# A change to a kernel

A Trainium2 kernel in raw Bass for eight cores. Each change is traced through the code before it is run; then its result is given, and at the end why.

## The inputs

From the reference program:

~~~python
kernel_name = 'mk_sandwich_d1_jaxref_4096_1839da'
def setup_inputs(seed: int = 0):
    np.random.seed(seed)
    _w = jnp.asarray
    def _L0_attn_setup():
        import math
        import jax, jax.numpy as jnp
        import numpy as np
        NUM_HEADS = 32
        HIDDEN = 4096
        HEAD_DIM = HIDDEN // NUM_HEADS
        NEG_INF = -1e+30
        def _alibi_slopes(n: int) -> jnp.ndarray:
            cp2 = 2 ** math.floor(math.log2(n))
            base = 2.0 ** (-2.0 ** (-(math.log2(cp2) - 3)))
            slopes = base ** np.arange(1, cp2 + 1, dtype=np.float64)
            if cp2 != n:
                extra_base = 2.0 ** (-2.0 ** (-(math.log2(2 * cp2) - 3)))
                rem = min(cp2, n - cp2)
                extra = extra_base ** np.arange(1, 1 + 2 * rem, 2, dtype=np.float64)
                slopes = np.concatenate([slopes, extra])
            return jnp.asarray(slopes, dtype=jnp.float32)
        key = jax.random.key(seed)
        k1, k2, k3 = jax.random.split(key, 3)
        B, S = (2, 2048)
        hidden_states = jax.random.normal(k1, (B, S, HIDDEN), dtype=jnp.float32)
        Wqkv = jax.random.normal(k2, (HIDDEN, NUM_HEADS * HEAD_DIM + 2 * HEAD_DIM), dtype=jnp.float32) * 0.02
        Wo = jax.random.normal(k3, (HIDDEN, HIDDEN), dtype=jnp.float32) * 0.02
        return {'hidden_states': hidden_states, 'Wqkv': Wqkv, 'Wo': Wo}
    _L0_attn_in = _L0_attn_setup()
    def _L0_ffn_setup():
        import jax, jax.numpy as jnp
        import numpy as np
        import math
        D = 4096
        TOKENS = (4, 2048)
        P = 0.8
        def conn_dense(kernel, x):
            w = jnp.where(kernel, jnp.asarray(1.0, x.dtype), jnp.asarray(-1.0, x.dtype))
            return x @ w
        def ei_dense(x, kernel, scale, p):
            in_dim = x.shape[-1]
            ne = round(in_dim * p)
            x_exc = x[..., :ne]
            x_inh = x[..., ne:]
            xx = jnp.concatenate([x_exc, -p / (1.0 - p) * x_inh], axis=-1)
            return scale * conn_dense(kernel, xx)
        key = jax.random.key(seed)
        ks = jax.random.split(key, 4)
        x = jax.random.normal(ks[0], (*TOKENS, D), dtype=jnp.float32)
        k0 = jax.random.bernoulli(ks[1], 0.5, (D, D))
        k1 = jax.random.bernoulli(ks[2], 0.5, (D, D))
        k2 = jax.random.bernoulli(ks[3], 0.5, (D, D))
        s = jnp.asarray(1.0 / math.sqrt(D), dtype=jnp.float32)
        return {'x': x, 'k0': k0, 's0': s, 'k1': k1, 's1': s, 'k2': k2, 's2': s}
    _L0_ffn_in = _L0_ffn_setup()
    _d = {
        "L0_attn_hidden_states": _L0_attn_in["hidden_states"],
        "L0_attn_Wqkv": _L0_attn_in["Wqkv"],
        "L0_attn_Wo": _L0_attn_in["Wo"],
        "L0_ffn_k0": _L0_ffn_in["k0"],
        "L0_ffn_s0": _L0_ffn_in["s0"],
        "L0_ffn_k1": _L0_ffn_in["k1"],
        "L0_ffn_s1": _L0_ffn_in["s1"],
        "L0_ffn_k2": _L0_ffn_in["k2"],
        "L0_ffn_s2": _L0_ffn_in["s2"],
    }
    _x0 = _d["L0_attn_hidden_states"]
    _d["L0_attn_hidden_states"] = jax.random.normal(jax.random.fold_in(jax.random.key(seed), 1), (8, 2048, 4096), dtype=_x0.dtype)
    del _x0
    return _d
~~~

## The kernel

This version passes the check below. Parts that the changes do not touch are left out, as marked.

~~~python
import functools
import math
import contextlib
import numpy as np
import ml_dtypes
import concourse.bass as bass
import concourse.mybir as mybir
from concourse.bass_utils import run_bass_kernel_spmd
F32 = mybir.dt.float32
BF16 = mybir.dt.bfloat16
U8 = mybir.dt.uint8
AF = mybir.ActivationFunctionType
ALU = mybir.AluOpType
D = 4096
S = 2048
NH = 32
HD = 128
NE = 3277
TB = 512
NB = 4
EPS = 1e-5
SCALE = float(np.float32(HD ** -0.5))
NEG = -1e30
EI = -4.0
NS = 4
S0, S1 = 2, 3
PV0 = 4
VW = 132
T0 = 6
def _slopes():
    base = 2.0 ** (-2.0 ** (-(math.log2(32) - 3)))
    return [float(np.float32(base ** (h + 1))) for h in range(NH)]
SLOPES = _slopes()
def _tier(h):
    if h < 4:
        return 64
    if h < 8:
        return 128
    if h < 12:
        return 256
    return 512
def _subtiles(h, qq, kt):
    qs = max(0, kt * 128 - qq * 512)
    T = _tier(h)
    qg0 = qq * 512 + qs
    qg_end = (qq + 1) * 512
    subs = []
    q = qg0
    while q < qg_end:
        q_hi = min(qg_end, (q // T + 1) * T)
        subs.append((q - qg0, q_hi - q, kt * 128 - (q_hi - 1)))
        q = q_hi
    return qs, 512 - qs, subs
def _plan_ebias():
    cols = {}
    for h in range(NH):
        for qq in range(4):
            for kt in range(4 * qq + 4):
                for _, _, delta in _subtiles(h, qq, kt)[2]:
                    cols.setdefault((h, delta), len(cols))
    tab = np.zeros((128, max(1, len(cols))), dtype=np.float32)
    p = np.arange(128, dtype=np.float64)
    for (h, delta), c in cols.items():
        tab[:, c] = (SLOPES[h] * (p + delta)).astype(np.float32)
    return cols, tab
EB_COLS, EB_TAB = _plan_ebias()
ORDER = [("qkv", 0), ("wo", 0),
         ("qkv", 1), ("f1", 0), ("f2", 0), ("f3", 0), ("wo", 1),
         ("qkv", 2), ("f1", 1), ("f2", 1), ("f3", 1), ("wo", 2),
         ("qkv", 3), ("f1", 2), ("f2", 2), ("wo", 3), ("f3", 2),
         ("f1", 3), ("f2", 3), ("f3a", 3), ("f3b", 3)]
LN_AT = {("wo", 0): [(0, 1)], ("qkv", 1): [(1, 0)], ("wo", 1): [(0, 2)],
         ("qkv", 2): [(1, 1)], ("wo", 2): [(0, 3)], ("qkv", 3): [(1, 2)],
         ("f3", 2): [(1, 3)]}
LN2_AT = {("wo", 1): 0, ("wo", 2): 1, ("f1", 3): 2}
ATT_AT = {("f1", 0): 1, ("f1", 1): 2, ("f1", 2): 3}
QKV_ORDER = [32, 33] + list(range(32))
NTILES = {"qkv": 34, "wo": 32, "f1": 32, "f2": 32, "f3": 32, "f3a": 32, "f3b": 32}
LAYER = {"f1": 0, "f2": 1, "f3": 2, "f3a": 2, "f3b": 2}
ROWS = {"f3a": (0, 1), "f3b": (2, 3)}
def rows_of(stage):
    return ROWS.get(stage[0], (0, 1, 2, 3))
BASE, AFFB, EVAB, EVDB = {}, {}, {}, {}
_n = _a = _ea = _ed = 0
for _st in ORDER:
    BASE[_st], AFFB[_st], EVAB[_st], EVDB[_st] = _n, _a, _ea, _ed
    _n += NTILES[_st[0]]
    _a += 32 if _st[0] in LAYER else 0
    if _st[0] == "qkv":
        _ea += 34
    elif _st[0] not in ("f1", "f2"):
        _ea += 8 * len(rows_of(_st))
    _ed += 32 if _st[0] in ("f1", "f2") else 0
NT_ALL = _n
LNI = {(0, 0): 0}
# ... lines 96 to 98 left out
XUSE = []
# ... lines 100 to 104 left out
XI = {use: n for n, use in enumerate(XUSE)}
N1 = {use: n for n, use in enumerate([x for x in XUSE if x[0] == 1])}
N2 = {use: n for n, use in enumerate([x for x in XUSE if x[0] == 2])}
RQ = {}
for _tl in range(4):
    RQ["x", 0, 0, _tl] = len(RQ)
for _st in ORDER:
    if _st[0] == "qkv" and _st[1] > 0:
        RQ["y", _st[1] - 1] = len(RQ)
    if _st == ("f3", 2):
# ... lines 115 to 121 left out
RQ["f", 3, 1] = len(RQ)
def att_steps(i):
    return [(h, kt) for h in range(NH) for kt in range(4 * i + 4)]
def step_weight(i, h, kt):
    qs, wd, subs = _subtiles(h, i, kt)
    return max(wd + 140 * len(subs), 652)
@functools.lru_cache(None)
def att_due(i):
    steps, turn, move = {}, {}, {}
    n = len(att_steps(i))
    cost = [step_weight(i, h, kt) for h, kt in att_steps(i)] + [652, 652]
    for j in range(n + 2):
        if i == 0:
            at = 16 * (4 + j // 4) + 4 * (j % 4) + 1
        else:
            at = 1002 * sum(cost[:j]) // sum(cost)
        steps.setdefault((at // 16, at % 16), []).append(j)
        h = head_end(i, j - 2)
        if h is not None:
            m = at + 4
            while m % 16 not in (6, 7, 8, 9):
                m += 1
            turn.setdefault((m // 16, m % 16), []).append(h)
            move.setdefault((m // 16, m % 16 + 2), []).append(h)
    return steps, turn, move
def head_end(i, j):
    steps = att_steps(i)
    if 0 <= j < len(steps) and steps[j][1] == 4 * i + 3:
        return steps[j][0]
    return None
LATE0 = {123: (29, 0), 127: (30, 1), 130: (31, T0)}
NO_ATT = ({}, {}, {})
ATT_BASE = {}
_j = 0
for _i in range(4):
    ATT_BASE[_i] = _j
    _j += len(att_steps(_i))
def diag_count(i):
    return sum(NH * 4 for _ in range(i))
def t_slots(stage):
    if stage in LN2_AT:
        return [5 + 4 * tl for tl in range(4)], [3 + 4 * tl for tl in range(4)]
    if stage[0] == "qkv" and stage[1] > 1:
        return [9 + 6 * tl for tl in range(4)], [7 + 6 * tl for tl in range(4)]
    return [6 + 6 * tl for tl in range(4)], [4 + 6 * tl for tl in range(4)]
def build_program():
    nc = bass.Bass("TRN2", target_bir_lowering=False)
    x_h = nc.dram_tensor("x", [S, D], F32, kind="ExternalInput").ap()
    wq_h = nc.dram_tensor("wq", [34, 128, D], F32, kind="ExternalInput").ap()
    wo_h = nc.dram_tensor("wo", [32, 128, D], F32, kind="ExternalInput").ap()
    k_h = [nc.dram_tensor(f"k{n}", [32, 128, D], U8, kind="ExternalInput").ap()
           for n in range(3)]
    sv_h = nc.dram_tensor("svals", [1, 4], F32, kind="ExternalInput").ap()
    id_h = nc.dram_tensor("ident", [128, 128], BF16, kind="ExternalInput").ap()
    onr_h = nc.dram_tensor("onesrow", [1, 128], F32, kind="ExternalInput").ap()
    tri_h = nc.dram_tensor("tri", [128, 128], F32, kind="ExternalInput").ap()
    cs_h = nc.dram_tensor("cs", [128, 1], F32, kind="ExternalInput").ap()
    eb_h = nc.dram_tensor("ebias", [128, EB_TAB.shape[1]], F32,
                          kind="ExternalInput").ap()
    x1_h = nc.dram_tensor("x1sp", [S, D], F32, kind="Internal").ap()
    wqb_h = nc.dram_tensor("wqb", [34, 128, D], BF16, kind="Internal").ap()
    wob_h = nc.dram_tensor("wob", [32, 128, D], BF16, kind="Internal").ap()
    out_h = nc.dram_tensor("out", [S, D], F32, kind="ExternalOutput").ap()
    ctx = contextlib.ExitStack()
    def sbt(name, shape, dt):
        return ctx.enter_context(nc.sbuf_tensor(name, shape, dt))
    Xb = sbt("Xb", [128, 32 * TB], BF16)
    Qb = sbt("Qb", [128, 32 * TB], BF16)
    Ub = sbt("Ub", [128, 32 * TB], BF16)
    Vx = sbt("Vx", [128, 32 * TB], BF16)
    KT = sbt("KT", [128, S], BF16)
    Vb = sbt("Vb", [128, 16, VW], BF16)
    wst = sbt("wst", [128, NS, D], BF16)
    xf = sbt("xf", [128, D], F32)
    zn = sbt("zn", [128, D], BF16)
    PT = sbt("PT", [128, 4, TB], BF16)
    At = sbt("At", [128, 2, 4, 128], BF16)
    rc = sbt("rc", [128, 4], F32)
    eb = sbt("eb_sb", [128, EB_TAB.shape[1]], F32)
    idt = sbt("idt", [128, 128], BF16)
    onr = sbt("onr", [1, 128], F32)
    tri = sbt("tri_sb", [128, 128], F32)
    cs = sbt("cs_sb", [128, 1], F32)
    sv1 = sbt("sv1", [1, 4], F32)
    svec = sbt("svec", [128, 12], F32)
    cst = sbt("cst", [128, 2], F32)
    bnx = sbt("bnx", [128, 2, 8, 6], F32)
    mvx = sbt("mvx", [128, 2, 2], F32)
    lnx = sbt("lnx", [128, 2, 4], F32)
    rsx = sbt("rsx", [128, 2], F32)
    bny = sbt("bny", [128, 4, 8, 6], F32)
    mvy = sbt("mvy", [128, 4, 2], F32)
    rsy = sbt("rsy", [128, 4], F32)
    c1 = sbt("c1", [128, 4, 4], F32)
    bnf = sbt("bnf", [128, 4, 8, 6], F32)
    mvf = sbt("mvf", [128, 4, 2], F32)
    rsf = sbt("rsf", [128, 4], F32)
    cc = sbt("cc", [128, 4], F32)
    cm = sbt("cm", [128, 4], F32)
    pb = [ctx.enter_context(nc.psum_tensor(f"pb{n}", [128, 512], F32))
          for n in range(8)]
    pt = {n: pb[n].ap().bitcast(BF16).rearrange("p (c n) -> p c n", n=128)
          for n in (0, 1, T0, T0 + 1)}
    def sem(name):
        return ctx.enter_context(nc.semaphore(name))
    sCon = sem("sCon")
    sIni = sem("sIni")
    sSv = sem("sSv")
    sX0 = [sem(f"sX0_{n}") for n in range(4)]
    sX3 = [sem(f"sX3_{n}") for n in range(4)]
    sR3 = sem("sR3")
    sO3 = sem("sO3")
    sOUT3 = sem("sOUT3")
    sW = [sem(f"sW{n}") for n in range(NS)]
    sCvt = sem("sCvt")
    sAff = sem("sAff")
    sTile = sem("sTile")
    sEvA = sem("sEvA")
    sEvD = sem("sEvD")
    sST = sem("sST")
    sMSK = sem("sMSK")
    sEXP = sem("sEXP")
    sPV = sem("sPV")
    sNM = sem("sNM")
    sAT = sem("sAT")
    sATe = sem("sATe")
    sMv = sem("sMv")
    sRs = sem("sRs")
    sZN = sem("sZN")
    sTr = sem("sTr")
    sTev = sem("sTev")
    sXL = [sem("sXL0"), sem("sXL1")]
    sX1 = sem("sX1")
    sX1S = [sem("sX1S0"), sem("sX1S1")]
    sO2 = sem("sO2")
    sOUT = [sem("sOUT0"), sem("sOUT1")]
    def fm(buf, c):
        return buf[:, c * TB:(c + 1) * TB]
    def tm(buf, tl, lo, hi):
        return buf[:, tl * D + lo:tl * D + hi]
    def t_dst(buf, r, tl):
        return buf[:, :].rearrange("p (c n) -> p c n", n=TB)[
            :, r * 8:r * 8 + 8, tl * 128:(tl + 1) * 128]
    def rows32(lo, hi, tl):
        half = (lo, hi)[tl // 2].ap().bitcast(F32)
        return half[:, (tl % 2) * D:(tl % 2 + 1) * D]
    LN_DST = {0: Vx, 1: Xb}
    def ln_dst(kind, i):
        return Qb if (kind, i) == (1, 3) else LN_DST[kind]
    class Once:
        def __init__(self, e):
            self.e = e
            self.seen = {}
        def wait_ge(self, s, v):
            if v > self.seen.get(id(s), 0):
                self.seen[id(s)] = v
                self.e.wait_ge(s, v)
    with ctx:
        with nc.Block() as blk:
            @blk.gpsimd
            def _(gp):
                ncvt = nf = 0
                for stage in ORDER:
                    kind, i = stage
                    if stage == ("wo", 1):
                        gp.wait_ge(sCvt, 16 * 66)
                    for p in range(NTILES[kind]):
                        n = BASE[stage] + p
                        if kind == "qkv":
                            src = (wq_h if i < 2 else wqb_h)[QKV_ORDER[p]]
                        elif kind == "wo":
                            src = (wo_h if i < 1 else wob_h)[p]
                        else:
                            src = k_h[LAYER[kind]][p]
                        if n in (0, 2):
                            gp.wait_ge(sX0[n + 1], 32)
                        if n >= NS:
                            gp.wait_ge(sTile, n - NS + 1)
                        gp.dma_start(out=wst[:, n % NS, :], in_=src
                                     ).then_inc(sW[n % NS], 16)
                        if kind in LAYER and i == 0:
                            nf += 1
                            if ncvt < nf * 66 // 96:
                                if ncvt < 32:
                                    gp.dma_start(out=wob_h[ncvt], in_=wo_h[ncvt]
                                                 ).then_inc(sCvt, 16)
                                else:
                                    gp.dma_start(out=wqb_h[ncvt - 32],
                                                 in_=wq_h[ncvt - 32]
                                                 ).then_inc(sCvt, 16)
                                ncvt += 1
                gp.wait_ge(sOUT[0], 16 * len(N2))
                gp.wait_ge(sOUT[1], 16 * len(N2))
                gp.wait_ge(sOUT3, 16 * 8)
            @blk.sync
            def _(sy):
                for tl in range(4):
                    for hf in range(2):
                        sy.dma_start(out=rows32(Ub, Xb, tl)[:, hf * 2048:(hf + 1) * 2048],
                                     in_=x_h[tl * 128:(tl + 1) * 128,
                                             hf * 2048:(hf + 1) * 2048]
                                     ).then_inc(sX0[tl], 16)
                    if tl == 0:
                        for dst, src in ((idt[:], id_h), (onr[:], onr_h), (sv1[:], sv_h),
                                         (tri[:], tri_h), (cs[:], cs_h), (eb[:], eb_h)):
                            sy.dma_start(out=dst, in_=src).then_inc(sCon, 16)
                sy.wait_ge(sTile, 8)
                for u, use in enumerate(XUSE):
                    kind, i, tl = use
                    row = i * TB + tl * 128
                    src = x1_h if kind == 2 else x_h
                    for hf in range(2):
                        if u > 0:
                            pk, pi, ptl = XUSE[u - 1]
                            if pk < 2:
                                sy.wait_ge(sZN, 4 * LNI[pk, pi] + ptl + 1)
                            if pk == 1:
                                sy.wait_ge(sX1S[hf], 16 * (N1[XUSE[u - 1]] + 1))
                            if pk == 2:
                                sy.wait_ge(sOUT[hf], 16 * (N2[XUSE[u - 1]] + 1))
                        sy.dma_start(out=xf[:, hf * 2048:(hf + 1) * 2048],
                                     in_=src[row:row + 128,
                                             hf * 2048:(hf + 1) * 2048]
                                     ).then_inc(sXL[hf], 16)
                    for hf in range(2):
                        if kind == 1:
                            sy.wait_ge(sX1, 2 * N1[use] + hf + 1)
                            sy.dma_start(out=x1_h[row:row + 128,
                                                  hf * 2048:(hf + 1) * 2048],
                                         in_=xf[:, hf * 2048:(hf + 1) * 2048]
                                         ).then_inc(sX1S[hf], 16)
                        if kind == 2:
                            sy.wait_ge(sO2, 2 * N2[use] + hf + 1)
                            sy.dma_start(out=out_h[row:row + 128,
                                                   hf * 2048:(hf + 1) * 2048],
                                         in_=xf[:, hf * 2048:(hf + 1) * 2048]
                                         ).then_inc(sOUT[hf], 16)
                for tl in range(4):
                    sy.wait_ge(sTile, BASE[("f1", "f2")[tl // 2], 3] + 32)
                    for hf in range(2):
                        if tl == 0:
                            sy.wait_ge(sX1S[hf], 16 * len(N1))
                        row = 3 * TB + tl * 128
                        sy.dma_start(out=rows32(Qb, Ub, tl)[:, hf * 2048:(hf + 1) * 2048],
                                     in_=x1_h[row:row + 128, hf * 2048:(hf + 1) * 2048]
                                     ).then_inc(sX3[tl], 16)
                for tl in range(4):
                    for hf in range(2):
                        row = 3 * TB + tl * 128
                        sy.wait_ge(sO3, 2 * tl + hf + 1)
                        sy.dma_start(out=out_h[row:row + 128, hf * 2048:(hf + 1) * 2048],
                                     in_=rows32(Qb, Ub, tl)[:, hf * 2048:(hf + 1) * 2048]
                                     ).then_inc(sOUT3, 16)
            @blk.tensor
            def _(t):
                tw = Once(t)
                free = {}
                def bank(b):
                    if b in free:
                        tw.wait_ge(*free[b])
                    return pb[b]
                def weight(stage, p):
                    n = BASE[stage] + p
                    if stage[0] in LAYER:
                        tw.wait_ge(sAff, AFFB[stage] + p + 1)
                    else:
                        tw.wait_ge(sW[n % NS], 16 * (n // NS + 1))
                    return wst[:, n % NS, :]
                def pv(i, j):
                    h, kt = att_steps(i)[j]
                    qs, wd, _ = _subtiles(h, i, kt)
                    g = ATT_BASE[i] + j
                    hh = i * NH + h
                    tw.wait_ge(sEXP, g + 1)
                    for q in range(qs // 128, 4):
                        if kt == 0:
                            bank(PV0 + q)
                        m = t.matmul(pb[PV0 + q][:, 0:129],
                                     PT[:, g % 4, q * 128 - qs:q * 128 - qs + 128],
                                     Vb[:, kt, 0:129],
                                     start=(kt == 0), stop=(kt == 4 * i + q))
                        if kt == 4 * i + q:
                            free[PV0 + q] = (sNM, 4 * hh + q + 1)
                    m.then_inc(sPV, 1)
                def att_transpose(i, h, b):
                    hh = i * NH + h
                    tw.wait_ge(sNM, 4 * hh + 4)
                    bank(b)
                    for q in range(4):
                        m = t.transpose(pt[b][:, q, :], At[:, hh % 2, q, :], idt[:])
                    m.then_inc(sAT, 1)
                    free[b] = (sATe, hh + 1)
                def att(i, j):
                    if j >= 2:
                        pv(i, j - 2)
                    steps = att_steps(i)
                    if j >= len(steps):
                        return
                    h, kt = steps[j]
                    qs, wd, _ = _subtiles(h, i, kt)
                    g = ATT_BASE[i] + j
                    tw.wait_ge(sEvA, EVAB["qkv", i] + 2 + h + 1)
                    bank(S0 + g % 2)
                    t.matmul(pb[S0 + g % 2][:, 0:wd],
                             KT[:, kt * 128:(kt + 1) * 128],
# ... lines 427 to 429 left out
                def transposes(kind, i, tl, r):
                    L = 4 * LNI[kind, i] + tl
                    rows = tm(Qb, tl, 0, D) if L < 4 else zn[:, :]
                    tw.wait_ge(sZN, L + 1)
                    b = T0 + r % 2
                    bank(b)
                    for c in range(8):
                        m = t.transpose(pt[b][:, c, :],
                                        rows[:, (r * 8 + c) * 128:
                                             (r * 8 + c + 1) * 128], idt[:])
                    m.then_inc(sTr, 1)
                    free[b] = (sTev, 4 * L + r + 1)
                def beside(stage, p, r):
                    for kind, i in LN_AT.get(stage, []):
                        for tl, slot in enumerate(t_slots(stage)[0]):
                            if slot == p:
                                transposes(kind, i, tl, r)
                def first_kv(tl):
                    tw.wait_ge(sTev, 4 * tl + 4)
                    for p in range(2):
                        w = weight(("qkv", 0), p)
                        for c in range(32):
                            xs = Vx[:, c * TB + tl * 128:c * TB + tl * 128 + 128]
# ... lines 453 to 456 left out
                        if tl == 3:
                            m.then_inc(sTile, 1)
                            free[p] = (sEvA, p + 1)
                def feature_major(stage, src, due, ai, off, fo):
                    kind, i = stage
                    for p in range(2 if stage == ("qkv", 0) else 0, NTILES[kind]):
                        w = weight(stage, p)
                        b = (BASE[stage] + p) % 2
                        bank(b)
                        if fo == 33 and p == 1:
                            for tl in range(4):
                                for c in range(32):
                                    m = t.matmul(
                                        pb[b][:, tl * 128:(tl + 1) * 128],
                                        src[:, c * TB + tl * 128:
                                            c * TB + tl * 128 + 128],
                                        w[:, c * 128:(c + 1) * 128],
# ... lines 474 to 476 left out
                        else:
                            for c in range(32):
                                if kind == "f2" and p == 0 and c >= 29:
                                    tw.wait_ge(sEvD, EVDB["f1", i] + c + 1)
                                m = t.matmul(pb[b][:, :],
                                             w[:, c * 128:(c + 1) * 128],
                                             fm(src, c),
                                             start=(c == 0), stop=(c == 31))
                                if c == 31:
# ... lines 486 to 488 left out
                                if c % 2 == 1:
                                    for j in due[0].get((off + p, c // 2), []):
                                        att(ai, j)
                                    for h in due[1].get((off + p, c // 2), []):
                                        att_transpose(ai, h, 1 - b)
                        if kind == "qkv":
                            free[b] = (sEvA, EVAB[stage] + p + 1)
                        else:
                            free[b] = (sEvD, EVDB[stage] + p + 1)
                def token_major(stage, src):
                    kind, i = stage
                    rows = rows_of(stage)
                    for s in range(8):
                        for g in range(4):
# ... lines 503 to 509 left out
                            for ri, tl in enumerate(rows):
# ... lines 511 to 513 left out
                                for ii in range(8):
                                    c = g * 8 + ii
                                    m = t.matmul(
                                        pb[b][:, :],
                                        src[:, c * TB + tl * 128:
                                            c * TB + tl * 128 + 128],
                                        w[:, ii * 512:(ii + 1) * 512],
# ... lines 521 to 525 left out
                                beside(stage, p, tl)
                            if stage == ("wo", 0) and p == 0:
                                att_transpose(0, *LATE0[130])
                t.wait_ge(sCon, 6 * 16)
# ... lines 530 to 539 left out
                for stage in ORDER:
                    kind, i = stage
                    if kind == "qkv":
                        tw.wait_ge(sTev, 16 * (LNI[0, i] + 1))
                        feature_major(stage, Vx, att_due(0) if i == 0 else NO_ATT, 0, 0, 33)
# ... lines 545 to 561 left out
            def _(v):
# ... lines 563 to 566 left out
                v.memset(Vb[:, :, 128:129], 1.0)
                def affine_to(kidx):
                    while done["aff"] < kidx:
                        a = done["aff"]
                        st = [x for x in ORDER if x[0] in LAYER
                              and AFFB[x] <= a < AFFB[x] + 32][0]
                        n = BASE[st] + a - AFFB[st]
                        vw.wait_ge(sW[n % NS], 16 * (n // NS + 1))
                        v.tensor_scalar(wst[:, n % NS, :], wst[:, n % NS, :],
                                        2.0, -1.0, ALU.mult, ALU.add
                                        ).then_inc(sAff, 1)
                        done["aff"] = a + 1
                def row_stats(use):
                    kind, i, tl = use
                    L = 4 * LNI[kind, i] + tl
                    rows = rows32(Ub, Xb, tl) if L < 4 else xf
                    for j in range(8):
                        v.bn_stats(bnx[:, L % 2, j, :], rows[:, j * 512:(j + 1) * 512])
                    v.drain()
                    v.bn_aggr(mvx[:, L % 2, :],
                              bnx[:, L % 2, :, :].rearrange("p a b -> p (a b)")
                              ).then_inc(sMv, 1)
                def normalise(use):
                    kind, i, tl = use
                    L = 4 * LNI[kind, i] + tl
                    vw.wait_ge(sRs, RQ["x", kind, i, tl] + 1)
                    rows, dst = xf[:, :], zn[:, :]
                    if L < 4:
                        rows, dst = rows32(Ub, Xb, tl), tm(Qb, tl, 0, D)
                    else:
                        vw.wait_ge(sTr, 4 * L)
                    v.tensor_scalar(dst, rows, mvx[:, L % 2, 0:1],
                                    rsx[:, L % 2:L % 2 + 1],
                                    ALU.subtract, ALU.mult).then_inc(sZN, 1)
                def ln0(i):
                    for tl in range(4):
                        use = (0, i, tl)
                        vw.wait_ge(sXL[0], 16 * (XI[use] + 1))
                        vw.wait_ge(sXL[1], 16 * (XI[use] + 1))
                        row_stats(use)
                        yield
                        normalise(use)
                        yield
# ... lines 610 to 628 left out
                def final_constants(key, i, lo, hi):
                    vw.wait_ge(sRs, RQ[key] + 1)
                    v.scalar_tensor_tensor(cm[:, lo:hi], mvf[:, lo:hi, 0], -1.0,
                                           rsf[:, lo:hi], ALU.mult, ALU.mult)
                    v.drain()
                    v.tensor_tensor(cc[:, lo:hi], cm[:, lo:hi], c1[:, i, lo:hi], ALU.add)
                    v.drain()
                def last_residual(rows):
                    final_constants(("f", 3, rows[0] // 2), 3, rows[0], rows[-1] + 1)
                    for tl in rows:
                        vw.wait_ge(sX3[tl], 32)
                        for hf in range(2):
                            lo, hi = hf * 2048, (hf + 1) * 2048
                            x1 = rows32(Qb, Ub, tl)[:, lo:hi]
                            v.scalar_tensor_tensor(x1, tm(Xb, tl, lo, hi),
                                                   rsf[:, tl:tl + 1], x1,
                                                   ALU.mult, ALU.add).then_inc(sR3, 1)
                            yield
                def ln2(i):
                    final_constants(("f", i), i, 0, 4)
                    for tl in range(4):
                        for hf in range(2):
                            vw.wait_ge(sXL[hf], 16 * (XI[2, i, tl] + 1))
                            lo, hi = hf * 2048, (hf + 1) * 2048
                            v.scalar_tensor_tensor(
                                xf[:, lo:hi], tm(Xb, tl, lo, hi),
                                rsf[:, tl:tl + 1], xf[:, lo:hi],
                                ALU.mult, ALU.add)
                            v.drain()
                            v.tensor_scalar(xf[:, lo:hi], xf[:, lo:hi],
                                            cc[:, tl:tl + 1], None, ALU.add
                                            ).then_inc(sO2, 1)
                            yield
                def att_mask(i, j):
                    steps = att_steps(i)
                    if j < len(steps):
                        h, kt = steps[j]
                        g = ATT_BASE[i] + j
                        if kt >= 4 * i:
                            vw.wait_ge(sST, g + 1)
                            v.tensor_tensor(pb[S0 + g % 2][:, 0:128],
                                            pb[S0 + g % 2][:, 0:128],
                                            tri[:], ALU.add).then_inc(sMSK, 1)
                    if j >= 2:
                        h, kt = steps[j - 2]
                        q = kt - 4 * i
                        hh = i * NH + h
                        if q == 0 and hh >= 2:
                            vw.wait_ge(sAT, hh - 1)
                        if q >= 0:
                            vw.wait_ge(sPV, ATT_BASE[i] + j - 1)
                            v.reciprocal(rc[:, q:q + 1], pb[PV0 + q][:, 128:129])
                            v.drain()
                            v.tensor_scalar(At[:, hh % 2, q, :], pb[PV0 + q][:, 0:128],
                                            rc[:, q:q + 1], None, ALU.mult
                                            ).then_inc(sNM, 1)
                def att_move(i, h, b):
                    vw.wait_ge(sAT, i * NH + h + 1)
                    v.tensor_scalar(fm(Qb, h).rearrange("p (q n) -> p q n", n=128),
                                    pt[b][:, 0:4, :], 1.0, None, ALU.mult
                                    ).then_inc(sATe, 1)
                def hidden(stage, dst, p):
                    vw.wait_ge(sTile, BASE[stage] + p + 1)
                    layer = ("f1", "f2").index(stage[0])
                    ps = pb[(BASE[stage] + p) % 2]
                    if p < 26:
                        m = v.tensor_scalar(fm(dst, p), ps[:, :],
                                            svec[:, 4 + layer:5 + layer], 0.0,
                                            ALU.mult, ALU.max)
                        if p == 25:
                            v.drain()
                            m = v.tensor_scalar(fm(dst, p), fm(dst, p), cs[:, 0:1],
                                                None, ALU.mult)
                    else:
                        m = v.tensor_scalar(fm(dst, p), ps[:, :],
                                            svec[:, 7 + layer:8 + layer], 0.0,
                                            ALU.mult, ALU.min)
                    m.then_inc(sEvD, 1)
                def slice_stats(stage, s, src, st):
                    rows = rows_of(stage)
                    for ri, tl in enumerate(rows):
                        vw.wait_ge(sEvA, EVAB[stage] + len(rows) * s + ri + 1)
                        v.bn_stats(st[:, tl, s, :], tm(src, tl, s * 512, (s + 1) * 512))
                def whole_stats(st, mv, rows):
                    v.drain()
                    for tl in rows:
                        m = v.bn_aggr(mv[:, tl, :],
                                      st[:, tl, :, :].rearrange("p a b -> p (a b)"))
                    m.then_inc(sMv, 1)
                for tl in range(5):
                    if tl < 4:
                        vw.wait_ge(sX0[tl], 32)
                        row_stats((0, 0, tl))
                    if tl > 0:
                        normalise((0, 0, tl - 1))
                vw.wait_ge(sIni, 1)
                v.tensor_scalar(svec[:, 0:4], pb[S0][:, 0:4], 1.0, None, ALU.mult
                                ).then_inc(sSv, 1)
                v.drain()
                v.tensor_scalar(svec[:, 4:6], svec[:, 0:2], 2.0, None, ALU.mult)
                v.tensor_scalar(svec[:, 6:7], svec[:, 2:3], 1.0, None, ALU.mult)
                v.tensor_scalar(svec[:, 7:9], svec[:, 0:2], 2.0 * EI, None, ALU.mult)
                due, ai = NO_ATT, None
                for stage in ORDER:
                    kind, i = stage
                    if kind == "qkv":
                        if i == 0:
                            due = att_due(0)
                            for p in range(34):
                                for e in range(16):
                                    for j in due[0].get((p, e), []):
                                        att_mask(0, j)
                                    for h in due[2].get((p, e), []):
                                        att_move(0, h, 1 - (BASE[stage] + p) % 2)
                            for j in range(120, 131):
                                if j < 130:
                                    att_mask(0, j)
                                if j in LATE0:
                                    att_move(0, *LATE0[j])
                        else:
                            for side in rest + [ln1(i - 1)]:
                                for _ in side:
                                    pass
                    elif kind in ("f1", "f2"):
                        if kind == "f1":
                            ai = ATT_AT.get(stage)
                            due = att_due(ai) if ai else NO_ATT
                        side = ln2(LN2_AT[stage]) if stage in LN2_AT else iter(())
                        off = 0 if kind == "f1" else 32
                        ahead = 32 if stage == ("f2", 2) else 34
                        dst = Ub if kind == "f1" else Vx
                        affine_to(AFFB[stage] + 2)
                        for p in range(32):
                            affine_to(AFFB[stage] + min(p + 3, ahead))
                            for e in range(16):
                                for j in due[0].get((off + p, e), []):
                                    att_mask(ai, j)
                                for h in due[2].get((off + p, e), []):
                                    att_move(ai, h, 1 - (BASE[stage] + p) % 2)
                            hidden(stage, dst, p)
                            if p >= 2 and p % 3 == 0:
                                next(side, None)
                        for _ in side:
                            pass
                    else:
                        src, st, mv = (Ub, bny, mvy) if kind == "wo" else (Xb, bnf, mvf)
                        sides = [ln0(li) if k == 0 else ln1(li)
                                 for k, li in LN_AT.get(stage, [])]
                        if stage in LN2_AT:
                            sides.append(ln2(LN2_AT[stage]))
                        if kind == "f3b":
                            sides.append(last_residual((0, 1)))
                        if kind != "wo":
                            affine_to(AFFB[stage] + 2)
                        ahead = {"f3a": 64}.get(kind, 32)
                        for s in range(8):
                            for g in range(4):
                                if kind != "wo":
                                    affine_to(AFFB[stage] + min(4 * s + g + 3, ahead))
                                if g == 1 and s > 0:
                                    slice_stats(stage, s - 1, src, st)
                                p = 4 * s + g
                                if kind == "f3" and not (
                                        p < 24 and p % 6 in (2, 3, 5)):
                                    continue
                                if kind == "f3b" and p % 4:
                                    continue
                                for side in sides:
                                    if next(side, 1) is None:
                                        break
                        if kind == "wo":
                            rest = sides
                        else:
                            for side in sides:
                                for _ in side:
                                    pass
                        slice_stats(stage, 7, src, st)
                        whole_stats(st, mv, rows_of(stage))
                for _ in last_residual((2, 3)):
                    pass
            @blk.scalar
            def _(s):
                sw = Once(s)
                def rstd(key, var, dst):
                    sw.wait_ge(sMv, RQ[key] + 1)
                    n = {"x": 1}.get(key[0], 4) if len(key) != 3 else 2
                    lx = lnx[:, RQ[key] % 2, 0:n]
                    s.activation(lx, var, AF.Ln, bias=cst[:, 0:1])
                    s.drain()
                    s.activation(dst, lx, AF.Exp, scale=cst[:, 1:2]
                                 ).then_inc(sRs, 1)
                def rstd_row(kind, i, tl):
                    L = 4 * LNI[kind, i] + tl
                    rstd(("x", kind, i, tl), mvx[:, L % 2, 1:2],
                         rsx[:, L % 2:L % 2 + 1])
                def t_evac(kind, i, tl):
                    L = 4 * LNI[kind, i] + tl
                    for r in range(4):
                        sw.wait_ge(sTr, 4 * L + r + 1)
                        s.activation(t_dst(ln_dst(kind, i), r, tl),
                                     pt[T0 + r % 2][:, :, :], AF.Identity
                                     ).then_inc(sTev, 1)
                def beside(stage, p):
                    for kind, i in LN_AT.get(stage, []):
                        slots, rows = t_slots(stage)
                        for tl in range(4):
                            if slots[tl] == p:
                                t_evac(kind, i, tl)
                            if rows[tl] == p:
                                rstd_row(kind, i, tl)
                def add_constant(u):
                    sw.wait_ge(sR3, u + 1)
                    x1 = rows32(Qb, Ub, u // 2)[:, u % 2 * 2048:(u % 2 + 1) * 2048]
                    s.activation(x1, x1, AF.Identity, bias=cc[:, u // 2:u // 2 + 1]
                                 ).then_inc(sO3, 1)
                def exps(i, j):
                    h, kt = att_steps(i)[j]
                    qs, wd, subs = _subtiles(h, i, kt)
                    g = ATT_BASE[i] + j
                    sw.wait_ge(sST, g + 1)
                    if kt >= 4 * i:
                        sw.wait_ge(sMSK, diag_count(i) + 4 * h + kt - 4 * i + 1)
                    sw.wait_ge(sPV, g - 3)
                    for off, w, delta in subs:
                        col = EB_COLS[h, delta]
                        m = s.activation(PT[:, g % 4, off:off + w],
                                         pb[S0 + g % 2][:, off:off + w],
                                         AF.Exp, bias=eb[:, col:col + 1], scale=SCALE)
                    m.then_inc(sEXP, 1)
                for tl in range(5):
                    if tl < 4:
                        rstd_row(0, 0, tl)
                    if tl > 0:
                        t_evac(0, 0, tl - 1)
                due, ai = NO_ATT, None
                for stage in ORDER:
                    kind, i = stage
                    if kind == "qkv":
                        due = att_due(0) if i == 0 else NO_ATT
                        for p in range(34):
                            for e in range(16):
                                for j in due[0].get((p, e), []):
                                    exps(0, j)
                            beside(stage, p)
                            sw.wait_ge(sTile, BASE[stage] + p + 1)
                            ps = pb[(BASE[stage] + p) % 2]
                            if p == 0:
                                m = s.activation(KT[:, i * TB:(i + 1) * TB],
                                                 ps[:, :], AF.Identity)
                            elif p == 1:
                                m = s.activation(
# ... lines 880 to 884 left out
                            m.then_inc(sEvA, 1)
                            if i > 0 and p == (3 if i > 1 else 0):
                                rstd(("y", i - 1), mvy[:, :, 1], rsy[:, :])
                        if i == 0:
# ... lines 889 to 902 left out
                    else:
                        dst = Ub if kind == "wo" else Xb
                        rows = rows_of(stage)
                        for sl in range(8):
                            for g in range(4):
                                p = 4 * sl + g
                                beside(stage, p)
                                if g == 3:
                                    sw.wait_ge(sTile, BASE[stage] + p + 1)
                                    for ri, tl in enumerate(rows):
# ... lines 913 to 922 left out
                                        m.then_inc(sEvA, 1)
                                if p == 0 and stage in LN2_AT:
                                    rstd(("f", LN2_AT[stage]), mvf[:, :, 1], rsf[:, :])
                                if p == 0 and kind == "f3b":
                                    rstd(("f", 3, 0), mvf[:, 0:2, 1], rsf[:, 0:2])
                                if kind == "f3b" and p in (8, 12, 16, 20):
                                    add_constant((p - 8) // 4)
                                if p == 0 and stage == ("f3", 2):
                                    rstd(("y", 3), mvy[:, :, 1], rsy[:, :])
                rstd(("f", 3, 1), mvf[:, 2:4, 1], rsf[:, 2:4])
# ... lines 933 to 935 left out
def _consts():
    ident = np.eye(128, dtype=ml_dtypes.bfloat16)
    onesrow = np.ones((1, 128), dtype=np.float32)
    pp = np.arange(128)
    tri = np.where(pp[:, None] > pp[None, :], np.float32(NEG),
                   np.float32(0.0)).astype(np.float32)
    cs = np.where(25 * 128 + pp[:, None] < NE, np.float32(1.0),
                  np.float32(EI)).astype(np.float32)
    return ident, onesrow, tri, cs
def _by_features(w):
    nf = w.shape[1] // 128
    return np.ascontiguousarray(
        w.reshape(32, 128, nf, 128).transpose(2, 1, 0, 3)).reshape(nf, 128, D)
def _by_slices(w):
    return np.ascontiguousarray(
        w.reshape(4, 8, 128, 8, 512).transpose(3, 0, 2, 1, 4)).reshape(32, 128, D)
# ... lines 952 to 973 left out
~~~

## The check

Each version is built for the chip and then run in the instruction-level simulator with its race detector on. The run must end, and the outputs must be finite and agree with the reference within bounds. A version can fail by a data race, a semaphore race, a deadlock, NaN or inf, wrong values, a read of memory that it has not written, or a refusal by the build. The simulator fills memory that was never written with NaN and refuses most reads of bytes that still belong to an earlier tile.

## Change 1, to the kernel above

~~~diff
--- before.py
+++ after.py
@@ -234,6 +234,7 @@
     sOUT3 = sem("sOUT3")
     sW = [sem(f"sW{n}") for n in range(NS)]
     sCvt = sem("sCvt")
+    sCvq = sem("sCvq")
     sAff = sem("sAff")
     sTile = sem("sTile")
     sEvA = sem("sEvA")
@@ -284,11 +285,13 @@
                 for stage in ORDER:
                     kind, i = stage
                     if stage == ("wo", 1):
-                        gp.wait_ge(sCvt, 16 * 66)
+                        gp.wait_ge(sCvt, 16 * 32)
+                    if stage == ("qkv", 3):
+                        gp.wait_ge(sCvq, 16 * 34)
                     for p in range(NTILES[kind]):
                         n = BASE[stage] + p
                         if kind == "qkv":
-                            src = (wq_h if i < 2 else wqb_h)[QKV_ORDER[p]]
+                            src = (wq_h if i < 3 else wqb_h)[QKV_ORDER[p]]
                         elif kind == "wo":
                             src = (wo_h if i < 1 else wob_h)[p]
                         else:
@@ -299,16 +302,16 @@
                             gp.wait_ge(sTile, n - NS + 1)
                         gp.dma_start(out=wst[:, n % NS, :], in_=src
                                      ).then_inc(sW[n % NS], 16)
-                        if kind in LAYER and i == 0:
+                        if kind in LAYER and i < 2:
                             nf += 1
-                            if ncvt < nf * 66 // 96:
+                            if ncvt < nf * 66 // 190:
                                 if ncvt < 32:
                                     gp.dma_start(out=wob_h[ncvt], in_=wo_h[ncvt]
                                                  ).then_inc(sCvt, 16)
                                 else:
                                     gp.dma_start(out=wqb_h[ncvt - 32],
                                                  in_=wq_h[ncvt - 32]
-                                                 ).then_inc(sCvt, 16)
+                                                 ).then_inc(sCvq, 16)
                                 ncvt += 1
                 gp.wait_ge(sOUT[0], 16 * len(N2))
                 gp.wait_ge(sOUT[1], 16 * len(N2))
@@ -759,8 +762,9 @@
                         dst = Ub if kind == "f1" else Vx
                         affine_to(AFFB[stage] + 2)
                         for p in range(32):
-                            affine_to(AFFB[stage] + min(p + 3, ahead))
                             for e in range(16):
+                                if e == 9:
+                                    affine_to(AFFB[stage] + min(p + 3, ahead))
                                 for j in due[0].get((off + p, e), []):
                                     att_mask(ai, j)
                                 for h in due[2].get((off + p, e), []):
~~~

### Trace

1. Hunks in order.
   - Hunk 1 adds the semaphore `sCvq`.
   - Hunk 2 changes the wait before `("wo", 1)` to `sCvt` at 16*32. It adds a wait on `sCvq` at 16*34 before `("qkv", 3)`, and makes `qkv` read `wq_h` for i = 0, 1, 2 and `wqb_h` only for i = 3.
   - Hunk 3 spreads the weight copies over `kind in LAYER and i < 2` with divisor 190, and the `wqb_h` copies now increment `sCvq`.
   - Hunk 4 moves Vector's `affine_to(AFFB[stage] + min(p + 3, ahead))` in f1/f2 from before the `e` loop to e == 9. It touches `wst`, `sW` and `sAff`.

2. Hunk 1. About forty names are declared with `sem(...)`, some of them lists, which is below the 256 on the core, of which some are reserved. `sCvq` is created by the same helper, before the block, and is used on the gpsimd queue only.

3. Are all 32 `wob_h` copies issued before gpsimd waits for 512? Tiles with i == 0 in LAYER before `("wo", 1)` are f1, f2 and f3 of block 0, so nf runs 1 to 96.
   - nf = 1: 66//190 = 0, no copy. nf = 2: 132//190 = 0. nf = 3: 198//190 = 1, so copy 0 goes.
   - nf = 47: 3102//190 = 16.
   - nf = 92: 6072//190 = 31. nf = 93: 6138//190 = 32, so copy 31 is issued and ncvt becomes 32.
   - nf = 95: 6270//190 = 33, so copy index 32, the first wqb copy, is issued on `sCvq`. nf = 96: 6336//190 = 33, nothing.

   The quotient grows by at most 1 per tile, so one copy per tile keeps up. `sCvt` receives exactly 32*16 = 512 before the wait, and the wait asks for 512.

4. Are all 34 `wqb_h` copies issued before the wait for 544? The stages f1, f2 and f3 of block 1 come before `("wo", 2)` and `("qkv", 3)`, so nf reaches 192.
   - nf = 97: 6402//190 = 33. nf = 98: 6468//190 = 34, copy index 33 goes.
   - nf = 189: 12474//190 = 65. nf = 190: 12540//190 = 66, copy index 65, which is `wqb_h[33]`.
   - nf = 192: 12672//190 = 66, so no index 66 and no access at `wqb_h[34]`.

   `sCvq` ends at 34*16 = 544, the value that is waited for.

5. Can one of these waits pass while a copy has not landed? The Trainium skill's DMA page warns that a shared semaphore with several DMAs in flight can reach a partial count from mixed completions. Here each wait is for the full total of its semaphore. No further `sCvt` increment exists after copy 31, and none on `sCvq` after copy 65. The single wqb copy issued before `("wo", 1)` no longer counts on `sCvt`, because its line reads `.then_inc(sCvq, 16)`. The total can be reached only when every copy has landed.

6. Is any bf16 copy read before its wait? `wob_h` is read for i >= 1, first at `("wo", 1)`, after the `sCvt` wait on the same issuing engine. `wqb_h` is read for i >= 3 by `(wq_h if i < 3 else wqb_h)`, first at `("qkv", 3)`, after the `sCvq` wait. `("qkv", 2)` used to read `wqb_h` and now reads the external input `wq_h` with a cast from F32 to bf16. Cast during DMA belongs to the gpsimd path, which is the issuing engine, and `("qkv", 1)` has the same shapes: [128, D] F32 into `wst[:, n % NS, :]`. The values are the same bf16 rounding either way. Copies running during block 1 only read `wq_h`, as the tile loads do, so no write meets those reads.

7. Can the gpsimd wait stall others in a circle? The conversion copies have no inputs that depend on an engine. They finish by themselves, so both waits end. The tile loads keep `gp.wait_ge(sTile, n - NS + 1)` and one outstanding load per `sW` slot.

8. Hunk 4: is tile p's affine always done before Vector waits on Tensor work inside tile p? Tensor's `weight` waits for `sAff` at AFFB + p + 1.
   - p = 0: `affine_to(AFFB[stage] + 2)` stands before the loop, so tiles 0 and 1 are ready. Masks for e = 0 to 8 wait on attention steps inside Tensor tile 0, which needs only `sAff` AFFB + 1. At e == 9 the call goes to AFFB + 3, tile 2.
   - p = 15: iteration 14 went to AFFB + 17, so tiles through 16 are ready, and Tensor tile 15 needs AFFB + 16.
   - p = 31: iteration 30 went to AFFB + 33, beyond tile 31.

   Tensor always has the current tile and the next one before Vector starts iteration p, so the moved call gates nothing that Vector itself waits for.

9. Does the moved call wait on something that Vector must still produce? At iteration p it waits for the load of stage tile p + 2. That load needs `sTile` at BASE + p + 2 - 3 = BASE + p - 1. `hidden(stage, dst, p - 1)` already waited for BASE + p. For p = 0 it needs BASE - 1, and the tiles behind that count belong to an earlier stage: tiles up to BASE - 2, whose work does not need this stage's evacuations. That load depends on no more than it did with the call at the start of the iteration.

10. Do banks close a cycle? From p = 2 on, Tensor tile p needs bank (BASE + p) % 2, which is freed by `hidden` of p - 2 or, where tile p - 1 transposed into it, by `att_move` in iteration p - 1. `att_transpose(ai, h, 1 - b)` needs `sEvD` of tile p - 1. All these precede Vector's iteration p. `att_move` falls at e = 8 to 11 of the same tile, with its transpose two groups earlier (6 to 9). At e == 9 the affine comes before a move or mask of that position, and it needs only a loaded tile. The f2 read of `fm(src, c)` for c >= 29 waits on f1's last `hidden` calls, which come before f2's loop.

11. Stage ends: with `ahead` 34, f1 at p = 31 reaches two tiles of f2. Tile 1 of f2 needs `sTile` BASE + 30, already met by `hidden` of tile 30. For `("f2", 2)` `ahead` is 32, so nothing crosses `("wo", 3)`. e == 9 occurs in every iteration, attention or not, so no affine is skipped and the later f3 calls find the same `done["aff"]`.

12. Did the old position separate two Vector instructions that need it? The VectorE page says the pipeline flush does not make a same-engine read-after-write safe. The neighbours now joined are `hidden`, or at p = 0 of f1 the affine of tile 1, followed by `att_mask`. `hidden` writes `Ub` or `Vx`, and the affine writes `wst`. `att_mask` reads S banks, PV banks, `tri` and `rc`, with a drain between `reciprocal` and its use. `att_move` reads `pt[b]` after `sAT`. None reads the predecessor's output. The affine touches the slot of tile p + 2, while Tensor reads tile p or p + 1, which are other slots of four.

13. Partly left-out code (att, feature_major, token_major, first_kv, ln1) hides some matmul and increment lines. The diff does not alter them, and the printed parts fix their places.

14. Weighing: the counts 512 and 544 match the issued copies exactly, no copy index runs past 65, and the affine lead of at least one tile holds at both ends. The riskiest access is the load from `wqb_h` in `("qkv", 3)`, closed by `gp.wait_ge(sCvq, 16 * 34)`. Next is the later affine, closed by `affine_to(AFFB[stage] + 2)` and the previous iteration's call. The forecast is that the version passes.

Verdict before the run: it passes the check (chance of passing: 96 in 100).

### Result

The version passed the check. It also gave the right result on a Trainium2 chip.

## Why change 1 passed

A near version failed with a semaphore race:

~~~text
SemaphoreRace: Pool (I-469) waits for semaphore $118 sCvt >= 512, which can be met by Pool (I-461) (incremented it to 512) and also by Pool (I-466) (incremented it to 528): on hardware the wait may pass after either.
~~~

From that version to this one:

~~~diff
--- before.py
+++ after.py
@@ -235,4 +235,5 @@
     sW = [sem(f"sW{n}") for n in range(NS)]
     sCvt = sem("sCvt")
+    sCvq = sem("sCvq")
     sAff = sem("sAff")
     sTile = sem("sTile")
@@ -287,5 +288,5 @@
                         gp.wait_ge(sCvt, 16 * 32)
                     if stage == ("qkv", 3):
-                        gp.wait_ge(sCvt, 16 * 66)
+                        gp.wait_ge(sCvq, 16 * 34)
                     for p in range(NTILES[kind]):
                         n = BASE[stage] + p
@@ -311,5 +312,5 @@
                                     gp.dma_start(out=wqb_h[ncvt - 32],
                                                  in_=wq_h[ncvt - 32]
-                                                 ).then_inc(sCvt, 16)
+                                                 ).then_inc(sCvq, 16)
                                 ncvt += 1
                 gp.wait_ge(sOUT[0], 16 * len(N2))
~~~

The weak place is the `wob_h` wait. With `ncvt < nf * 66 // 190`, copy 31, the last into `wob_h`, is issued at nf = 93. Copy 32, the first into `wqb_h`, is issued at nf = 95, still before `("wo", 1)`. So 33 copies are issued before Pool reaches `gp.wait_ge(sCvt, 16 * 32)`. What keeps this right is the later copies' `).then_inc(sCvq, 16)`: `sCvt` then totals exactly 512, which requires every `wob_h` copy to have landed.

The near version put copy 32 on `sCvt` as well. Its message shows this: the wait for 512 can be met by I-461 (to 512) and by I-466 (to 528). Each copy adds 16, so the increment to 512 is the 32nd, copy 31, and the increment to 528 is copy 32. The checker's rule for these copies is that an increment which the wait did not count must be ordered after the wait or after the increments that the wait counted; that of copy 32 is ordered after neither. The Trainium skill's DMA page gives the chip's reason: DMAs sharing a semaphore can fill its count with early engine completions before the earlier one has landed. The near version on the chip: not run.

The second wait, `gp.wait_ge(sCvq, 16 * 34)`, equals 34 copies, the last issued at nf = 190 of 192. The moved `affine_to` stays safe because Tensor's current tile is already prepared when Vector enters iteration p.

The trace in hindsight. The forecast was right. Step 5 decided it, on the counts of steps 3 and 4, which recount correctly; it saw that the early `wqb_h` copy "no longer counts on `sCvt`", which is the near version's fault.

Step 2, "About forty names", is false: `sem(...)` is bound to 32 names, making 44 semaphores, still below the 256 on the core, of which some are reserved.

Step 8, "iteration 30 went to AFFB + 33", is false for `("f2", 2)`: there `ahead` is 32, so it went to AFFB + 32. "Tensor always has the current tile and the next one" also fails there at p = 31, which has only its current tile prepared; that suffices. Step 14 repeats the error: its "affine lead of at least one tile holds at both ends" is false at that same iteration, where the lead is zero.

Step 13 relied on partly left-out lines. The pass settles, for this simulator and the chip run, the doubts about the later affine and about loading `("qkv", 2)` from `wq_h`.

To carry over. When a batch of DMAs on one semaphore is spread out so that a wait covers only its first part, count what is issued before that wait; if any DMA of the later part is among them, give that part its own semaphore, issue it behind the wait, or let the wait take the total of all that is issued before it, unless its increments are ordered after those that the wait counts.
